# Masked attention, routed experts, rotary attention and an MLP on residual rows

A Trainium2 kernel in raw Bass, and a series of changes to it. Each change is traced through the code, then its result is given.

The kernel runs each NeuronCore engine as its own instruction stream and orders them only by semaphores. Rows stay in `x_sb`; layer 0 attention, the 16 experts behind their gate, layer 1 attention with rotary embedding and a last MLP each normalize rows, multiply on the tensor engine through PSUM and add back into `x_sb`. The experts run in two rounds of `RING` = 8: the sync queue loads token rows into the two halves of `xg`, the tensor engine turns them and multiplies by ring slots of `w1_ring` and `w2_ring`, the scalar engine copies results into `y_sb`, and the sync queue stores them to `expert_out`. The gpsimd queue refills the weight ring and at the end gathers the expert rows back. For layer 1 the scalar and gpsimd engines split queries and keys into three bf16 parts, which the sync queue writes to `parts_d` and loads again, stacked, into `stack`.

## The inputs

The reference program's inputs, by name, type and shape:

~~~text
L0_attn_x: float32 [8, 256, 128]
L0_attn_Wq: float32 [128, 128]
L0_attn_bq: float32 [128]
L0_attn_Wk: float32 [128, 128]
L0_attn_bk: float32 [128]
L0_attn_Wv: float32 [128, 128]
L0_attn_bv: float32 [128]
L0_attn_Wo: float32 [128, 128]
L0_attn_bo: float32 [128]
L0_ffn_gate_w: float32 [16, 128]
L0_ffn_w1: float32 [16, 128, 512]
L0_ffn_w2: float32 [16, 512, 128]
L1_attn_Wq: float32 [128, 128]
L1_attn_bq: float32 [128]
L1_attn_Wk: float32 [128, 128]
L1_attn_bk: float32 [128]
L1_attn_Wv: float32 [128, 128]
L1_attn_bv: float32 [128]
L1_attn_Wo: float32 [128, 128]
L1_attn_bo: float32 [128]
L1_ffn_W1: float32 [128, 512]
L1_ffn_b1: float32 [512]
L1_ffn_W2: float32 [512, 128]
L1_ffn_b2: float32 [128]
~~~

## The kernel

This version passes the check below. Parts that the changes do not touch are left out, as marked.

~~~python
from contextlib import ExitStack
import concourse.bass as bass
from concourse import mybir
F32 = mybir.dt.float32
BF16 = mybir.dt.bfloat16
U32 = mybir.dt.uint32
ALU = mybir.AluOpType
ACT = mybir.ActivationFunctionType
AX_X = mybir.AxisListType.X
P = 128
BATCH, SEQ, DM = 8, 256, 128
HEADS = 16
HD = DM // HEADS
HV = HD + 1
TILES = BATCH * SEQ // P
TOKENS = TILES * P
CH = 4
CHUNKS = TILES // CH
CT = CH * P
KT = SEQ // P
GROUPS = 4
JH = HEADS // GROUPS
ITERS = BATCH * GROUPS
VW = JH * HV
TOPU = 27
ROUNDS = 4
MASKED = 1024.0
SCALE = HD ** -0.5
EPS = 1e-5
NEG = -3.0e38
EXPERTS, HID = 16, 512
HC = HID // P
CAP = 160
CAPH = CAP // 2
SLOTS = EXPERTS * CAP
RING = 8
XB = 4
ER = TILES * EXPERTS
PARTS = 3
STACK = PARTS * PARTS * HD
def build(nc, x, w0, bqk0, bv0, bo0, gate, w1, w2, w5, bqk1, bv1, bo1, ffw1, ffb1, ffw2, ffb2,
          ident_d, neg_ident_d, hmask_d, cos_d, sin_d, triu_d, rev_d, spill_d, out):
    with ExitStack() as ctx:
        def sb(name, shape, dt=F32):
            return ctx.enter_context(nc.sbuf_tensor(name, shape, dt))
        def sem(name):
            return ctx.enter_context(nc.semaphore(name))
        def pair(name):
            return [sem(f"{name}0"), sem(f"{name}1")]
        dispatched = nc.dram_tensor("dispatched", (SLOTS + TOKENS, DM), F32, kind="Internal").ap()
        parts_d = nc.dram_tensor("parts_d", (BATCH, 2, PARTS, HD, HEADS * SEQ), BF16, kind="Internal").ap()
        expert_out = nc.dram_tensor("expert_out", (SLOTS, DM), F32, kind="Internal").ap()
# ... lines 53 to 98 left out
        s_sb = sb("s_sb", [P, 2, 4, SEQ])
        e_sb = sb("e_sb", [P, 2, 4, SEQ])
        pt_sb = sb("pt_sb", [P, 2, 2, KT, SEQ])
        recip = sb("recip", [P, KT, JH])
        hT = sb("hT", [P, 2, HC, CT])
        rope = [e_sb[:].rearrange("p a b n -> p (a b n)").rearrange("p (i j n) -> p i j n", i=2, j=2), rope_t]
        parts = [hT[:, s].rearrange("p c n -> p (c n)").bitcast(BF16).rearrange("p (a i n) -> p a i n", i=2, n=CT) for s in range(2)]
        left = s_sb[:, 0].rearrange("p u n -> p (u n)").rearrange("p (i n) -> p i n", i=2)
        logits = sb("logits", [P, TILES, EXPERTS])
        rt = sb("rt", [P, 4, TILES, EXPERTS])
        mask_b = sb("mask_b", [P, TILES, EXPERTS], BF16)
        rs = sb("rs", [P, 9, TILES])
        slot_idx = sb("slot_idx", [P, TILES], U32)
        back_idx = sb("back_idx", [P, TILES], U32)
        xg = sb("xg", [CAPH, 2, XB * 2, DM])
        y_sb = sb("y_sb", [CAPH, RING, 2, DM])
        ehT = sb("ehT", [P, 2, HC, CAP])
        xeT = sb("xeT", [P, 2, CAP])
        ps = ctx.enter_context(nc.psum_tensor("ps", [P, 8, 512], F32))
        x_in = [sem(f"x_in{c}") for c in range(CHUNKS)]
        consts_in, late_in, route_in, ff_in = sem("consts_in"), sem("late_in"), sem("route_in"), sem("ff_in")
        setup_done = sem("setup_done")
        setup_dve = sem("setup_dve")
        stats_done = sem("stats_done")
        ln_step = sem("ln_step")
        rstd_done = sem("rstd_done")
        normed = sem("normed")
        bias_added = sem("bias_added")
        rows_T = sem("rows_T")
        rowsT_saved = sem("rowsT_saved")
        proj_done = pair("proj_done")
        q_saved, k_saved, v_saved = pair("q_saved"), pair("k_saved"), pair("v_saved")
        rope_in = sem("rope_in")
        rope_step_q, rope_step_k = sem("rope_step_q"), sem("rope_step_k")
        q_staged, v_staged = sem("q_staged"), pair("v_staged")
        scores_done = pair("scores_done")
        k_staged = sem("k_staged")
# ... lines 136 to 145 left out
        pv_done = pair("pv_done")
        ot_saved = pair("ot_saved")
        ctx_T = pair("ctx_T")
        recip_done, ctx_done = pair("recip_done"), pair("ctx_done")
        out_done, res_done = pair("out_done"), pair("res_done")
        logits_done, logits_saved = sem("logits_done"), sem("logits_saved")
        rstep = sem("rstep")
        gate_exp = sem("gate_exp")
        mask_done = sem("mask_done")
        cum_done = sem("cum_done")
        slots_ready = sem("slots_ready")
        zeroed = sem("zeroed")
        scattered = sem("scattered")
        xg_in = [sem(f"xg_in{s}") for s in range(2)]
        w_in = [sem(f"w_in{r}") for r in range(RING)]
        w_again = [sem(f"w_again{r}") for r in range(RING)]
        xe_T, xeT_done = sem("xe_T"), sem("xeT_done")
        eh_done, relu_done = sem("eh_done"), sem("relu_done")
        ey_done, y_saved = sem("ey_done"), sem("y_saved")
        y_out = sem("y_out")
        gathered = [sem(f"gathered{c}") for c in range(CHUNKS)]
        moe_added = sem("moe_added")
        h_done, h_saved_a, h_saved_v = sem("h_done"), sem("h_saved_a"), sem("h_saved_v")
        ff_done, added = sem("ff_done"), sem("added")
        part_made, left_made, parts_out, stack_zeroed, stack_in = (sem(n) for n in (
            "part_made", "left_made", "parts_out", "stack_zeroed", "stack_in"))
        stored = sem("stored")
        block = ctx.enter_context(nc.Block())
        ps_q, ps_k, ps_v, ps_qr, ps_kr = (ps[:, i, :] for i in range(2, 7))
        ps_down = ps[:, 3, :]
        def ps_T(m):
            return ps[:, m % 2, :]
        def ps_qkv0(c):
            own, other = c % 2, 1 - c % 2
            return [ps[:, i, :] for i in ((2, 3, 4) if c == 0 else (other, own, other))]
        def ps_out(L):
            return ps[:, 2 if L else 1, :]
        ps_logits = ps[:, 0, 0:CH * EXPERTS]
        ps_scores0 = ps[:, 2:4, :].rearrange("p a (b n) -> p (a b) n", b=KT)
        def ps_scores(hp):
            return ps[:, 2 * hp:2 * hp + 2, :].rearrange("p a (b n) -> p (a b) n", b=KT)
        ps_o = ps[:, 6, 0:SEQ]
        ps_ctx = ps[:, 7, 0:SEQ]
        def staggered(a, b):
            order = [(a, 0), (a, 1)] + [e for c in range(2, CHUNKS) for e in ((a, c), (b, c - 2))]
            return order + [(b, CHUNKS - 2), (b, CHUNKS - 1)]
# ... lines 192 to 195 left out
        AT = {e: m for m, e in enumerate(IN0 + OUT0 + IN1 + OUT1)}
        LEAD = 3
        OUT_LAG = 3
        OUT_AT = [(c + 1) * ITERS // CHUNKS - 1 + OUT_LAG for c in range(CHUNKS - 1)]
        LOOPS = list(zip([LEAD] + [i + 2 for i in OUT_AT], OUT_AT + [ITERS - 1]))
        NORMS = {"qkv0": 0, "gates": 1, "qkv1": 2, "mlp": 3}
        def mask_unit(engine, hp, u):
            engine.tensor_scalar(mask[:, hp, u, :], s_sb[:, hp, u, :], top[:, hp, u, TOPU - 1:TOPU], peak[:, hp, u:u + 1],
                                 ALU.is_lt, ALU.add).then_inc(masked, 1)
        def rotate(engine, queue, c, j, step, done):
            r = rope[c % 2]
            queue.wait_ge(rope_in, 4 * c + 2 * j + 2)
            for i, f in enumerate((cos_t, sin_t)):
                engine.tensor_tensor(r[:, i, j, :], r[:, i, j, :], f[:], ALU.mult).then_inc(step, 1)
            queue.wait_ge(step, 2 * c + 2)
            engine.tensor_tensor(qk_all[:, j, c * CT:(c + 1) * CT], r[:, 0, j, :], r[:, 1, j, :], ALU.add).then_inc(done, 1)
        @block.sync
        def _(sp):
            rows = x.rearrange("b (t p) d -> p (b t) d", p=P)
            for c in range(CHUNKS):
                sp.dma_start(x_sb[:, c * CH:(c + 1) * CH, :], rows[:, c * CH:(c + 1) * CH, :]).then_inc(x_in[c], 16)
            for dst, src in ((ident[:], ident_d), (neg_ident[:], neg_ident_d), (hmask[:], hmask_d), (wqkvo[0][:], w0), (bqk[0][:], bqk0),
                             (bv_b[0][:], bv0.partition_broadcast(P)), (bo_b[0][:], bo0.partition_broadcast(P))):
                sp.dma_start(dst, src).then_inc(consts_in, 16)
            for dst, src in ((wqkvo[1][:], w5), (bqk[1][:], bqk1), (bv_b[1][:], bv1.partition_broadcast(P)),
                             (bo_b[1][:], bo1.partition_broadcast(P)), (cos_t[:], cos_d), (sin_t[:], sin_d)):
                sp.dma_start(dst, src).then_inc(late_in, 16)
            for dst, src in ((gate_sb[:], gate), (triu[:], triu_d), (rev[:], rev_d), (spill[:], spill_d)):
                sp.dma_start(dst, src).then_inc(route_in, 16)
            for dst, src in ((ffw1_sb[:], ffw1), (ffw2_sb[:], ffw2.rearrange("(c p) d -> p c d", p=P)),
                             (ffb1_sb[:], ffb1), (ffb2_b[:], ffb2.partition_broadcast(P))):
                sp.dma_start(dst, src).then_inc(ff_in, 16)
            for r in range(RING):
                sp.dma_start(w1_ring[:, r], w1[r]).then_inc(w_in[r], 16)
                sp.dma_start(w2_ring[:, r], w2[r].rearrange("(c p) d -> p c d", p=P)).then_inc(w_in[r], 16)
            sp.wait_ge(setup_dve, 2)
            sp.dma_start(dispatched[0:SLOTS, :].rearrange("(a p) d -> p a d", p=P), zero_rows[:].unsqueeze(1).to_broadcast([P, SLOTS // P, DM])).then_inc(zeroed, 16)
            sp.wait_ge(scattered, 16 * TILES)
            def load_rows(i, s):
                e0 = i * RING + s * XB
                sp.dma_start(xg[:, s], dispatched[bass.ds(e0 * CAP, XB * CAP), :].rearrange("(a p) d -> p a d", p=CAPH))\
                    .then_inc(xg_in[s], 16)
            def store_rows(i, r):
                e = i * RING + r
                sp.wait_ge(y_saved, i * RING + r + 1)
                sp.dma_start(expert_out[bass.ds(e * CAP, CAP), :].rearrange("(a p) d -> p a d", p=CAPH), y_sb[:, r])\
                    .then_inc(y_out, 16)
            load_rows(0, 0)
            load_rows(0, 1)
            for r in range(RING):
                store_rows(0, r)
                if r % XB == XB - 1:
                    load_rows(1, r // XB)
            for r in range(RING):
                store_rows(1, r)
            sp.wait_ge(stack_zeroed, 2 * RING)
            for c in range(CHUNKS):
                sp.wait_ge(part_made, PARTS * (c + 1))
                for b in (2 * c, 2 * c + 1):
                    for a in range(PARTS):
                        for i in range(2):
                            sp.dma_start(parts_d[b, i, a].rearrange("d (h t) -> h d t", h=HEADS),
                                         parts[c % 2][:, a, i, b % 2 * SEQ:(b % 2 + 1) * SEQ]).then_inc(parts_out, 16)
                    sp.wait_ge(parts_out, 16 * 2 * PARTS * (b + 1))
                    if b >= 2:
                        sp.wait_ge(scores_done[1], 2 * GROUPS * (b - 1))
                    if b:
                        sp.wait_ge(stack_in, 16 * 4 * b)
                    rows = b % 2 * 2 * HEADS
                    for a in range(PARTS):
                        sp.dma_start(stack[a * STACK // PARTS:(a + 1) * STACK // PARTS, rows:rows + HEADS, :],
                                     parts_d[b, 0, a].unsqueeze(0).to_broadcast([PARTS, HD, HEADS * SEQ])).then_inc(stack_in, 16)
                    sp.dma_start(stack[0:STACK, rows + HEADS:rows + 2 * HEADS, :],
                                 parts_d[b, 1].rearrange("a d n -> (a d) n").unsqueeze(0).to_broadcast([PARTS, PARTS * HD, HEADS * SEQ]))\
                        .then_inc(stack_in, 16)
            with sp.Fori(0, CHUNKS) as c:
                sp.wait_ge(added, c + 1)
                sp.dma_start(out.rearrange("b (t p) d -> p (b t) d", p=P)[:, bass.ds(c * CH, CH), :],
                             x_sb[:, bass.ds(c * CH, CH), :]).then_inc(stored, 16)
            sp.wait_ge(stored, 16 * CHUNKS)
        @block.gpsimd
        def _(pool):
# ... lines 278 to 280 left out
            def rstd(n, c):
                pool.wait_ge(ln_step, (CH + 1) * (n * CHUNKS + c + 1))
                if n == 0 and c == 0:
                    pool.wait_ge(setup_done, 1)
                cs = slice(c * CH, (c + 1) * CH)
                nc.gpsimd.tensor_tensor(ln_rstd[:, cs], ln_ve[:, cs], neg_half[:, cs], ALU.pow).then_inc(rstd_done, 1)
            def add_bias(n, c, bias):
                pool.wait_ge(normed, CH * (n * CHUNKS + c + 1))
                xs = x_sb[:, c * CH:(c + 1) * CH, :]
                nc.gpsimd.tensor_tensor(xs, xs, bias[:].unsqueeze(1).to_broadcast([P, CH, DM]), ALU.add).then_inc(bias_added, 1)
            def spread(dst, i, it, hp):
                b, g = it // GROUPS, it % GROUPS
                src = qk_all[:, i, bass.ds(b * SEQ, SEQ)].unsqueeze(1).to_broadcast([P, 2, SEQ])
                m = hmask[:, bass.ds(g * JH + 2 * hp, 2)].unsqueeze(2).to_broadcast([P, 2, SEQ])
                return nc.gpsimd.tensor_tensor(dst[:, 2 * hp:2 * hp + 2, :], src, m, ALU.mult)
            def stage_q(it, hp):
                if it is not first:
                    pool.wait_ge(scores_done[0], 2 * it + hp - 1)
                spread(q_st, 0, it, hp).then_inc(q_staged, 1)
            def leave(c, a):
                pool.wait_ge(part_made, PARTS * c + a + 1)
                whole = qk_all[:, :, c * CT:(c + 1) * CT] if a == 0 else left
                nc.gpsimd.tensor_tensor(left, whole, parts[c % 2][:, a], ALU.subtract).then_inc(left_made, 1)
            def stage_k(it, hp):
                if it is not first:
                    pool.wait_ge(probs_T[0], 2 * (2 * it + hp - 1))
                spread(k_st, 1, it, hp).then_inc(k_staged, 1)
# ... lines 308 to 327 left out
                def half(it, hp, values, following):
                    if following is not None:
                        stage_q(following, hp)
                    stage_k(it, hp)
                    if values is not None and hp == 0:
                        stage_v(0, values)
                    masks(it, hp)
                def step(it):
                    half(it, 0, it - 1, it + 1)
                    half(it, 1, it - 1, it + 1)
# ... lines 338 to 363 left out
            def serve1():
# ... lines 365 to 368 left out
                for c in range(1, CHUNKS):
# ... lines 370 to 374 left out
                    for t in range(c - 1, CHUNKS if c == CHUNKS - 1 else c):
                        add_bias(2, t, bo_b[1])
                    with pool.Fori(done + PARTS, end) as it:
                        stage_v(1, it - 1)
                    done = end
                stage_v(1, ITERS - 1)
            rstd(0, 0)
            rstd(0, 1)
            pool.wait_ge(consts_in, 16 * 7)
            serve0()
            rstd(1, CHUNKS - 1)
            pool.wait_ge(zeroed, 16)
            pool.wait_ge(slots_ready, 2)
            for t in range(TILES):
                pool.indirect_dma_start(dispatched[:, :], bass.IndirectOffsetOnAxis(slot_idx[:, t:t + 1], 0),
                                        xn_all[:, t, :], None).then_inc(scattered, 16)
            for r in range(RING):
                pool.wait_ge(ey_done, r + 1)
                pool.dma_start(w1_ring[:, r], w1[RING + r]).then_inc(w_again[r], 16)
                pool.dma_start(w2_ring[:, r], w2[RING + r].rearrange("(c p) d -> p c d", p=P)).then_inc(w_again[r], 16)
            pool.wait_ge(y_out, 16 * EXPERTS)
            pool.wait_ge(scattered, 16 * TILES)
            for c in range(CHUNKS + 1):
                if c < CHUNKS:
                    for t in range(c * CH, (c + 1) * CH):
                        pool.indirect_dma_start(xn_all[:, t, :], None, expert_out[:, :],
                                                bass.IndirectOffsetOnAxis(back_idx[:, t:t + 1], 0)).then_inc(gathered[c], 16)
                if c:
                    rstd(2, c - 1)
            pool.wait_ge(late_in, 16 * 6)
            for c in range(CHUNKS):
                rotate(nc.gpsimd, pool, c, 0, rope_step_q, q_saved[1])
                if c == 0:
                    for a in range(PARTS - 1):
                        leave(0, a)
            serve1()
            pool.wait_ge(ff_in, 16 * 4)
            for c in range(CHUNKS):
                rstd(3, c)
# ... lines 414 to 417 left out
        def _(act):
            def save_rowsT(use, c):
                m = AT[use, c]
                act.wait_ge(rows_T, m + 1)
                nc.scalar.activation(rowsT[:, m % 2, :], ps_T(m), ACT.Copy).then_inc(rowsT_saved, 1)
            def save_q(c):
                act.wait_ge(proj_done[0], 3 * c + 1)
                nc.scalar.activation(qk_all[:, 0, c * CT:(c + 1) * CT], ps_qkv0(c)[0], ACT.Identity, bias=bqk[0][:, 0:1]).then_inc(q_saved[0], 1)
            def save_rope(c):
                if c >= 2:
                    act.wait_ge(q_saved[1], c - 1)
                    act.wait_ge(k_saved[1], c - 1)
                for n, (i, j, p) in enumerate(((0, 0, ps_q), (1, 0, ps_qr), (0, 1, ps_k), (1, 1, ps_kr))):
                    act.wait_ge(proj_done[1], 5 * c + 1 + n)
                    nc.scalar.activation(rope[c % 2][:, i, j, :], p, ACT.Identity, bias=bqk[1][:, 2 * i + j:2 * i + j + 1]).then_inc(rope_in, 1)
            def part(c, a):
                if a == 0:
                    act.wait_ge(q_saved[1], c + 1)
                    act.wait_ge(k_saved[1], c + 1)
                    if c >= 2:
                        act.wait_ge(parts_out, 16 * 4 * PARTS * (c - 1))
                else:
                    act.wait_ge(left_made, (PARTS - 1) * c + a)
                whole = qk_all[:, :, c * CT:(c + 1) * CT] if a == 0 else left
                nc.scalar.activation(parts[c % 2][:, a], whole, ACT.Copy).then_inc(part_made, 1)
            def save_logits(c):
                act.wait_ge(logits_done, c + 1)
                nc.scalar.activation(logits[:, c * CH:(c + 1) * CH, :], ps_logits.rearrange("p (t e) -> p t e", e=EXPERTS),
                                     ACT.Copy).then_inc(logits_saved, 1)
            def save_hidden(c):
                for i in range(2):
                    act.wait_ge(h_done, HC * c + i + 1)
                    nc.scalar.activation(hT[:, c % 2, i, :], ps[:, 4 + i, :], ACT.Relu, bias=ffb1_sb[:, i:i + 1]).then_inc(h_saved_a, 1)
            def walk(entries):
                for (use, c), following in zip(entries, entries[1:] + [None]):
                    if following:
                        save_rowsT(*following)
                    if use == "mlp":
                        save_hidden(c)
# ... lines 457 to 465 left out
            def save_scores(it, hp):
                act.wait_ge(scores_done[0], 2 * it + hp + 1)
                if it is not first:
                    act.wait_ge(masked, 4 * (2 * it + hp - 1))
                nc.scalar.activation(s_sb[:, hp], ps_scores0, ACT.Copy).then_inc(scores_saved, 1)
            def top_exps(it, hp):
                n = 2 * it + hp
                for jj in range(2):
                    act.wait_ge(probs_T[0], 2 * n + jj + 1)
                    if it is not first:
                        act.wait_ge(pv_done[0], n - 1)
                    nc.scalar.activation(pt_sb[:, hp, jj].rearrange("p a n -> p (a n)"), ps[:, 4 + jj, :], ACT.Exp, scale=SCALE)\
                        .then_inc(pt_done[0], 1)
            def attention0():
                second = 1
                def first_half(it):
                    save_scores(it, 0)
                    if it is not first:
                        top_exps(it - 1, 0)
                    if it is not first and it is not second:
                        save_ot(0, it - 2)
                def second_half(it):
                    save_scores(it, 1)
                    if it is not first:
                        top_exps(it - 1, 1)
# ... lines 491 to 512 left out
            def save_pt(it, hp):
                n = 2 * it + hp
                act.wait_ge(probs_T[1], 2 * n + 1)
                if it is not first:
                    act.wait_ge(pv_done[1], n - 1)
                nc.scalar.activation(pt_sb[:, hp, 0].rearrange("p a n -> p (a n)"), ps[:, 4, :], ACT.Copy).then_inc(pt_done[1], 1)
            def save_ot(L, it):
                act.wait_ge(pv_done[L], 2 * it + 2)
                if it is not first:
                    act.wait_ge(ctx_T[L], it)
                nc.scalar.activation(ot_sb[:], ps_o, ACT.Copy).then_inc(ot_saved[L], 1)
            first = 0
            def attention1():
# ... lines 526 to 536 left out
                for c in range(1, CHUNKS):
                    for a in range(PARTS):
                        step(done + a, done + a - 1, done + a - 2)
                        part(c, a)
                    end = ITERS if c == CHUNKS - 1 else c * ITERS // CHUNKS
                    with act.Fori(done + PARTS, end) as it:
                        step(it, it - 1, it - 2)
                    done = end
                save_ot(1, ITERS - 2)
                save_rowsT("out1", 0)
                save_pt(ITERS - 1, 1)
                save_rowsT("out1", 1)
                save_ot(1, ITERS - 1)
            act.wait_ge(setup_done, 1)
            nc.scalar.activation(warm[:], neg_half[:, 0:1], ACT.Exp)
            act.wait_ge(consts_in, 16 * 7)
            save_rowsT("qkv0", 0)
            save_q(0)
            attention0()
            save_rowsT("out0", CHUNKS - 1)
            save_rowsT("gates", CHUNKS - 1)
            save_logits(CHUNKS - 1)
            act.wait_ge(rstep, 2)
            nc.scalar.activation(rt[:, 1], rt[:, 0], ACT.Exp).then_inc(gate_exp, 1)
            def save_y(e):
                act.wait_ge(ey_done, e + 1)
                if e >= RING:
                    act.wait_ge(y_out, 16 * (e - RING + 1))
                nc.scalar.activation(y_sb[:, e % RING].rearrange("p a d -> p (a d)"),
                                     ps[0:CAPH, 6 + e % 2, 0:2 * DM], ACT.Copy).then_inc(y_saved, 1)
            for e in range(EXPERTS):
                act.wait_ge(xe_T, e + 1)
                if e >= 2:
                    act.wait_ge(eh_done, 2 * (e - 2) + 2)
                nc.scalar.activation(xeT[:, e % 2, :], ps[:, e % 2, 0:CAP], ACT.Copy).then_inc(xeT_done, 1)
                if e >= 2:
                    save_y(e - 2)
            save_y(EXPERTS - 2)
            save_y(EXPERTS - 1)
            act.wait_ge(late_in, 16 * 6)
            save_rowsT("qkv1", 0)
            save_rope(0)
            save_rowsT("qkv1", 1)
            save_rowsT("qkv1", 2)
            part(0, 0)
            save_rope(1)
            part(0, 1)
            save_rowsT("qkv1", 3)
            save_rope(2)
            part(0, 2)
            save_rope(3)
            act.wait_ge(q_saved[1], 3)
            act.wait_ge(k_saved[1], 3)
            attention1()
            act.wait_ge(ff_in, 16 * 4)
            walk(OUT1[1:])
        @block.tensor
        def _(pe):
            first = 0
            def turn_rows(use, c):
# ... lines 597 to 603 left out
                for t in range(CH):
                    mm = nc.tensor.transpose(ps_T(m)[:, t * P:(t + 1) * P], xn_all[:, c * CH + t, :], ident[:])
                mm.then_inc(rows_T, 1)
            def qkv(L, c, rT, tile):
                w = wqkvo[L]
# ... lines 609 to 611 left out
                q, k, v = (ps_q, ps_k, ps_v) if L else ps_qkv0(c)
                nc.tensor.matmul(q, w[:, 0, :], rT, start=True, stop=True).then_inc(proj_done[L], 1)
                if L == 1:
                    nc.tensor.matmul(ps_qr, w[:, 4, :], rT, start=True, stop=True).then_inc(proj_done[L], 1)
                nc.tensor.matmul(k, w[:, 1, :], rT, start=True, stop=True).then_inc(proj_done[L], 1)
                if L == 1:
                    nc.tensor.matmul(ps_kr, w[:, 5, :], rT, start=True, stop=True).then_inc(proj_done[L], 1)
                if L == 0 and c:
                    pe.wait_ge(q_saved[0], c + 1)
                for t in range(CH):
                    mm = nc.tensor.matmul(v[:, t * P:(t + 1) * P], tile(t), w[:, 2, :], start=True, stop=True)
                mm.then_inc(proj_done[L], 1)
            def project(L, c, tile):
                if L and c:
                    pe.wait_ge(res_done[1], c)
                for t in range(CH):
                    mm = nc.tensor.matmul(ps_out(L)[:, t * P:(t + 1) * P], tile(t), wqkvo[L][:, 3, :], start=True, stop=True)
                mm.then_inc(out_done[L], 1)
            def gates(c, tile):
                for t in range(CH):
                    mm = nc.tensor.matmul(ps_logits[:, t * EXPERTS:(t + 1) * EXPERTS], tile(t), gate_sb[:], start=True, stop=True)
                mm.then_inc(logits_done, 1)
            def beside(use, c):
                if use == "qkv0":
# ... lines 636 to 645 left out
            def mlp(c, rT):
                for i in range(HC):
                    if c:
                        pe.wait_ge(h_saved_a if i < 2 else h_saved_v, 2 * c)
                    nc.tensor.matmul(ps[:, 4 + i, :], ffw1_sb[:, i * P:(i + 1) * P], rT, start=True, stop=True).then_inc(h_done, 1)
                if c:
                    mlp_down(c - 1)
                if c == CHUNKS - 1:
                    mlp_down(c)
            def mlp_down(c):
# ... lines 656 to 659 left out
                for t in range(CH):
                    for i in range(HC):
                        mm = nc.tensor.matmul(ps_down[:, t * P:(t + 1) * P], hT[:, c % 2, i, t * P:(t + 1) * P], ffw2_sb[:, i, :],
                                              start=(i == 0), stop=(i == HC - 1))
                mm.then_inc(ff_done, 1)
            def product(use, c):
                m = AT[use, c]
                pe.wait_ge(rowsT_saved, m + 1)
                rT = rowsT[:, m % 2, :]
                def tile(t):
                    return rT[:, t * P:(t + 1) * P]
# ... lines 671 to 678 left out
            def walk(entries):
                for e, following in zip(entries, entries[1:] + [None]):
                    if following:
                        turn_rows(*following)
                    product(*e)
            def scores(L, it, hp):
# ... lines 685 to 696 left out
                for jj in range(2):
# ... lines 698 to 702 left out
                    for qt in range(KT):
                        mm = nc.tensor.matmul(dst[:, 2 * jj + qt, :], q[:, qt * P:(qt + 1) * P], k, start=True, stop=True)
                mm.then_inc(scores_done[L], 1)
            def masked_scores(it, hp):
                n = 2 * it + hp
                b = it // GROUPS
                pe.wait_ge(k_staged, n + 1)
                for jj in range(2):
# ... lines 711 to 713 left out
                    for kt in range(KT):
# ... lines 715 to 717 left out
                        for qt in range(KT):
                            mm = nc.tensor.matmul(out[:, qt * P:(qt + 1) * P], mask[:, hp, 2 * jj + qt, kt * P:(kt + 1) * P], neg_ident[:],
                                                  start=False, stop=(qt == KT - 1), skip_group_check=True)
                    mm.then_inc(probs_T[0], 1)
            def turn(it, hp):
                n = 2 * it + hp
                for jj in range(2):
# ... lines 725 to 727 left out
                    for kt in range(KT):
                        for qt in range(KT):
                            mm = nc.tensor.transpose(ps[:, 4 + jj, kt * SEQ + qt * P:kt * SEQ + (qt + 1) * P],
                                                     e_sb[:, hp, 2 * jj + qt, kt * P:(kt + 1) * P], ident[:])
                    mm.then_inc(probs_T[1], 1)
            def sum_values(L, it, hp):
                n = 2 * it + hp
# ... lines 735 to 743 left out
                for kt in range(KT):
                    for jj in range(2):
                        j = 2 * hp + jj
                        mm = nc.tensor.matmul(ps_o[32 * j:32 * j + 32, :], v_st[:, kt, j, :], pt_sb[:, hp, jj, kt, :],
                                              start=(kt == 0), stop=(kt == KT - 1), skip_group_check=True)
                mm.then_inc(pv_done[L], 1)
            def turn_back(L, it):
                pe.wait_ge(ot_saved[L], it + 1)
                if it is not first:
                    pe.wait_ge(ctx_done[L], it)
                for qt in range(KT):
                    mm = nc.tensor.transpose(ps_ctx[:, qt * P:(qt + 1) * P], ot_sb[:, qt * P:(qt + 1) * P], ident[:])
                mm.then_inc(ctx_T[L], 1)
            def attention0():
                second = 1
                def first_half(it):
                    scores(0, it, 0)
                    masked_scores(it - 1, 0)
                    if it is not second:
                        sum_values(0, it - 2, 1)
# ... lines 764 to 802 left out
                def first_step(it):
                    scores(1, it, 1)
                    turn(it - 1, 1)
                    if it is not second:
                        turn_back(1, it - 2)
                    sum_values(1, it - 1, 0)
                def second_step(it):
                    if it is not last:
                        scores(1, it + 1, 0)
                    if it is not first:
                        sum_values(1, it - 1, 1)
                    turn(it, 0)
# ... lines 815 to 844 left out
            for t in range(1, TILES):
                mm = nc.tensor.matmul(ps[:, 6, t * EXPERTS:ER], ones_b[:], flat[:, 0:ER - t * EXPERTS], start=False,
                                      stop=(t == TILES - 1), skip_group_check=True)
            mm.then_inc(cum_done, 1)
            def expert_rows(e):
                s = (e // XB) % 2
                pe.wait_ge(xg_in[s], 16 * (e // RING + 1))
                if e >= 2:
                    pe.wait_ge(xeT_done, e - 1)
                for a in range(2):
                    mm = nc.tensor.transpose(ps[:, e % 2, a * CAPH:(a + 1) * CAPH], xg[:, s, 2 * (e % XB) + a, :], ident[0:CAPH, 0:CAPH])
                mm.then_inc(xe_T, 1)
            def expert_up(e):
                r = e % RING
                pe.wait_ge(w_in[r] if e < RING else w_again[r], 32)
                pe.wait_ge(xeT_done, e + 1)
                if e >= 2:
                    pe.wait_ge(relu_done, 2 * (e - 2) + 2)
                for bank in range(2):
                    for i in range(2):
                        c = 2 * bank + i
                        mm = nc.tensor.matmul(ps[:, 2 + 2 * (e % 2) + bank, i * CAP:(i + 1) * CAP],
                                              w1_ring[:, r, c * P:(c + 1) * P], xeT[:, e % 2, :], start=True, stop=True)
                    mm.then_inc(eh_done, 1)
            def expert_down(e):
                pe.wait_ge(relu_done, 2 * e + 2)
                if e >= 2:
                    pe.wait_ge(y_saved, e - 1)
                for a in range(2):
                    for c in range(HC):
                        mm = nc.tensor.matmul(ps[0:CAPH, 6 + e % 2, a * DM:(a + 1) * DM], ehT[:, e % 2, c, a * CAPH:(a + 1) * CAPH],
                                              w2_ring[:, e % RING, c, :], start=(c == 0), stop=(c == HC - 1))
                mm.then_inc(ey_done, 1)
            pe.wait_ge(logits_saved, CHUNKS)
            pe.wait_ge(slots_ready, 2)
            expert_rows(0)
            for e in range(EXPERTS):
                if e + 1 < EXPERTS:
                    expert_rows(e + 1)
                expert_up(e)
                if e:
                    expert_down(e - 1)
            expert_down(EXPERTS - 1)
            pe.wait_ge(relu_done, 2 * EXPERTS)
            pe.wait_ge(y_saved, EXPERTS)
            pe.wait_ge(late_in, 16 * 6)
            turn_rows("qkv1", 0)
            product("qkv1", 0)
            turn_rows("qkv1", 1)
            turn_rows("qkv1", 2)
            product("qkv1", 1)
            turn_rows("qkv1", 3)
            product("qkv1", 2)
            product("qkv1", 3)
            pe.wait_ge(rope_in, 4 * CHUNKS)
            pe.wait_ge(v_saved[1], TILES)
            attention1()
            pe.wait_ge(ff_in, 16 * 4)
            walk(OUT1[1:])
        @block.vector
        def _(dve):
            first = 0
# ... lines 907 to 916 left out
            def normalize(n, c):
                dve.wait_ge(rstd_done, n * CHUNKS + c + 1)
                for t in range(c * CH, (c + 1) * CH):
                    nc.vector.tensor_scalar(xn_all[:, t, :], x_sb[:, t, :], ln_mv[:, t, 0:1], ln_rstd[:, t:t + 1],
                                            ALU.subtract, ALU.mult).then_inc(normed, 1)
            def save_v(L, c, count):
                dve.wait_ge(proj_done[L], count)
                v = ps_v if L else ps_qkv0(c)[2]
                for t in range(CH):
                    dst = v_all[:, c * CH + t].rearrange("p g (j d) -> p g j d", d=HV)[:, :, :, 0:HD]
                    nc.vector.tensor_tensor(dst, v[:, t * P:(t + 1) * P].rearrange("p (g j d) -> p g j d", g=GROUPS, j=JH),
                                            bv_b[L][:].rearrange("p (g j d) -> p g j d", g=GROUPS, j=JH), ALU.add).then_inc(v_saved[L], 1)
            def save_kv0(c):
                dve.wait_ge(proj_done[0], 3 * c + 2)
                nc.vector.tensor_scalar(qk_all[:, 1, c * CT:(c + 1) * CT], ps_qkv0(c)[1], bqk[0][:, 1:2], None, ALU.add).then_inc(k_saved[0], 1)
                save_v(0, c, 3 * c + 3)
            def save_kv1(c):
                save_v(1, c, 5 * c + 5)
                rotate(nc.vector, dve, c, 1, rope_step_k, k_saved[1])
# ... lines 936 to 962 left out
            def max_half(it, hp):
                s = ps_scores(hp)
                dve.wait_ge(scores_done[1], 2 * it + hp + 1)
                nc.vector.tensor_reduce(row_max[:, :, hp], s, AX_X, ALU.max).then_inc(max_done, 1)
                dve.wait_ge(max_done, 2 * it + hp + 1)
                nc.vector.tensor_scalar(negm[:, hp, :], row_max[:, :, hp], -SCALE, None, ALU.mult).then_inc(neg_done, 1)
            def reciprocals(L, it):
                dve.wait_ge(ctx_T[L], it + 1)
                v = ps_ctx.rearrange("p (q j d) -> p q j d", q=KT, j=JH)
                nc.vector.reciprocal(recip[:], v[:, :, :, HD]).then_inc(recip_done[L], 1)
            def contexts(L, it):
                b, g = it // GROUPS, it % GROUPS
                v = ps_ctx.rearrange("p (q j d) -> p q j d", q=KT, j=JH)
                dve.wait_ge(recip_done[L], it + 1)
                dst = xn_all[:, bass.ds(b * KT, KT), bass.ds(g * JH * HD, JH * HD)].rearrange("p q (j d) -> p q j d", d=HD)
                nc.vector.tensor_tensor(dst, v[:, :, :, 0:HD], recip[:].unsqueeze(3).to_broadcast([P, KT, JH, HD]), ALU.mult)\
                    .then_inc(ctx_done[L], 1)
# ... lines 980 to 989 left out
                def step(it):
                    top_half(it, 0)
                    reciprocals(0, it - OUT_LAG)
                    top_half(it, 1, it - OUT_LAG)
# ... lines 994 to 1012 left out
            def save_pt(it, hp):
                n = 2 * it + hp
                dve.wait_ge(probs_T[1], 2 * n + 2)
                if it is not first:
                    dve.wait_ge(pv_done[1], n - 1)
                nc.vector.tensor_copy(pt_sb[:, hp, 1].rearrange("p a n -> p (a n)"), ps[:, 5, :]).then_inc(pt_done_v, 1)
            def attention1():
                max_half(first, 0)
# ... lines 1021 to 1038 left out
            def add_attention(L, c):
                dve.wait_ge(bias_added, (L * CHUNKS) + c + 1)
                dve.wait_ge(out_done[L], c + 1)
                xs = x_sb[:, c * CH:(c + 1) * CH, :]
                nc.vector.tensor_tensor(xs, xs, ps_out(L).rearrange("p (t d) -> p t d", d=DM), ALU.add).then_inc(res_done[L], 1)
                dve.wait_ge(res_done[L], c + 1)
                row_stats(2 * L + 1, c)
# ... lines 1046 to 1060 left out
            def step(ins):
                ins.then_inc(rstep, 1)
                steps[0] += 1
                dve.wait_ge(rstep, steps[0])
            def col(a):
                return a.unsqueeze(2).to_broadcast([P, TILES, EXPERTS])
# ... lines 1067 to 1089 left out
            def clear_slot(e):
                dve.wait_ge(ey_done, e + 1)
                for w in (w1_ring, w2_ring):
                    nc.vector.memset(w[STACK // 32 * 32:P, e % RING], 0.0).then_inc(stack_zeroed, 1)
            for e in range(EXPERTS):
                for bank in range(2):
                    dve.wait_ge(eh_done, 2 * e + bank + 1)
                    if e >= 2:
                        dve.wait_ge(ey_done, e - 1)
                    nc.vector.tensor_scalar(ehT[:, e % 2, 2 * bank:2 * bank + 2, :].rearrange("p c n -> p (c n)"),
                                            ps[:, 2 + 2 * (e % 2) + bank, 0:2 * CAP], 0.0, None, ALU.max).then_inc(relu_done, 1)
                if e >= RING + 2:
                    clear_slot(e - 2)
            clear_slot(EXPERTS - 2)
            clear_slot(EXPERTS - 1)
            def add_moe(c):
                dve.wait_ge(gathered[c], 16 * CH)
                for t in range(c * CH, (c + 1) * CH):
                    nc.vector.scalar_tensor_tensor(out=x_sb[:, t, :], in0=xn_all[:, t, :], scalar=weight[:, t:t + 1], in1=x_sb[:, t, :],
                                                   op0=ALU.mult, op1=ALU.add).then_inc(moe_added, 1)
                dve.wait_ge(moe_added, CH * (c + 1))
                row_stats(2, c)
# ... lines 1112 to 1122 left out
            def save_hidden(c):
                for i in range(2, HC):
                    dve.wait_ge(h_done, HC * c + i + 1)
                    nc.vector.tensor_scalar(hT[:, c % 2, i, :], ps[:, 4 + i, :], ffb1_sb[:, i:i + 1], 0.0, ALU.add, ALU.max).then_inc(h_saved_v, 1)
            def add_mlp(c):
                dve.wait_ge(bias_added, 2 * CHUNKS + c + 1)
                dve.wait_ge(ff_done, c + 1)
                xs = x_sb[:, c * CH:(c + 1) * CH, :]
                nc.vector.tensor_tensor(xs, xs, ps_down.rearrange("p (t d) -> p t d", d=DM), ALU.add).then_inc(added, 1)
            for c in range(CHUNKS + 3):
                if 1 <= c <= CHUNKS:
# ... lines 1134 to 1140 left out
def kernel(**inputs):
# ... lines 1142 to 1147 left out
    def columns(*rows):
        return np.ascontiguousarray(np.stack(rows, axis=1))
    d = np.arange(DM) % HD
    inv_freq = (f32(1.0) / f32(10000.0) ** (np.arange(0, HD, 2, dtype=f32) / f32(HD))).astype(f32)
    angle = (inv_freq[d % (HD // 2)][:, None] * np.tile(np.arange(SEQ, dtype=f32), CT // SEQ)[None, :]).astype(f32)
# ... lines 1153 to 1182 left out
    args = {k: nc.dram_tensor(f"in_{k}", v.shape, F32, kind="ExternalInput").ap() for k, v in arrays.items()}
    out = nc.dram_tensor("out_0", (BATCH, SEQ, DM), F32, kind="ExternalOutput").ap()
# ... lines 1185 to 1188 left out
~~~

## The check

Each version is built for the chip and then run in the instruction-level simulator with its race detector on. The run must end, and the outputs must be finite and agree with the reference within bounds. A version can fail by a data race (a PSUM bank conflict among them), a semaphore race, a deadlock, NaN or inf, wrong values, a read of memory that it has not written, or a refusal by the build. The simulator fills memory that was never written with NaN and refuses most reads of bytes that still belong to an earlier tile.

## Change 1, to the kernel above

~~~diff
--- before.py
+++ after.py
@@ -114,6 +114,7 @@
         y_sb = sb("y_sb", [CAPH, RING, 2, DM])
         ehT = sb("ehT", [P, 2, HC, CAP])
         xeT = sb("xeT", [P, 2, CAP])
+        yT = sb("yT", [P, 2, CAP])
         ps = ctx.enter_context(nc.psum_tensor("ps", [P, 8, 512], F32))
         x_in = [sem(f"x_in{c}") for c in range(CHUNKS)]
         consts_in, late_in, route_in, ff_in = sem("consts_in"), sem("late_in"), sem("route_in"), sem("ff_in")
@@ -161,7 +162,8 @@
         w_again = [sem(f"w_again{r}") for r in range(RING)]
         xe_T, xeT_done = sem("xe_T"), sem("xeT_done")
         eh_done, relu_done = sem("eh_done"), sem("relu_done")
-        ey_done, y_saved = sem("ey_done"), sem("y_saved")
+        ey_done, yT_saved = sem("ey_done"), sem("yT_saved")
+        y_turned, y_saved = sem("y_turned"), sem("y_saved")
         y_out = sem("y_out")
         gathered = [sem(f"gathered{c}") for c in range(CHUNKS)]
         moe_added = sem("moe_added")
@@ -244,7 +246,8 @@
             load_rows(0, 1)
             for r in range(RING):
                 store_rows(0, r)
-                if r % XB == XB - 1:
+                if r % XB == XB - 2:
+                    sp.wait_ge(xe_T, r + 2)
                     load_rows(1, r // XB)
             for r in range(RING):
                 store_rows(1, r)
@@ -558,8 +561,13 @@
             save_logits(CHUNKS - 1)
             act.wait_ge(rstep, 2)
             nc.scalar.activation(rt[:, 1], rt[:, 0], ACT.Exp).then_inc(gate_exp, 1)
+            def save_yT(e):
+                act.wait_ge(ey_done, e + 1)
+                if e >= 2:
+                    act.wait_ge(y_turned, e - 1)
+                nc.scalar.activation(yT[:, e % 2, :], ps[:, 6 + e % 2, 2 * DM:2 * DM + CAP], ACT.Copy).then_inc(yT_saved, 1)
             def save_y(e):
-                act.wait_ge(ey_done, e + 1)
+                act.wait_ge(y_turned, e + 1)
                 if e >= RING:
                     act.wait_ge(y_out, 16 * (e - RING + 1))
                 nc.scalar.activation(y_sb[:, e % RING].rearrange("p a d -> p (a d)"),
@@ -570,7 +578,12 @@
                     act.wait_ge(eh_done, 2 * (e - 2) + 2)
                 nc.scalar.activation(xeT[:, e % 2, :], ps[:, e % 2, 0:CAP], ACT.Copy).then_inc(xeT_done, 1)
                 if e >= 2:
-                    save_y(e - 2)
+                    save_yT(e - 2)
+                if e >= 3:
+                    save_y(e - 3)
+            save_yT(EXPERTS - 2)
+            save_y(EXPERTS - 3)
+            save_yT(EXPERTS - 1)
             save_y(EXPERTS - 2)
             save_y(EXPERTS - 1)
             act.wait_ge(late_in, 16 * 6)
@@ -870,11 +883,15 @@
                 pe.wait_ge(relu_done, 2 * e + 2)
                 if e >= 2:
                     pe.wait_ge(y_saved, e - 1)
+                for c in range(HC):
+                    mm = nc.tensor.matmul(ps[:, 6 + e % 2, 2 * DM:2 * DM + CAP], w2_ring[:, e % RING, c, :], ehT[:, e % 2, c, :],
+                                          start=(c == 0), stop=(c == HC - 1))
+                mm.then_inc(ey_done, 1)
+            def expert_back(e):
+                pe.wait_ge(yT_saved, e + 1)
                 for a in range(2):
-                    for c in range(HC):
-                        mm = nc.tensor.matmul(ps[0:CAPH, 6 + e % 2, a * DM:(a + 1) * DM], ehT[:, e % 2, c, a * CAPH:(a + 1) * CAPH],
-                                              w2_ring[:, e % RING, c, :], start=(c == 0), stop=(c == HC - 1))
-                mm.then_inc(ey_done, 1)
+                    mm = nc.tensor.transpose(ps[0:CAPH, 6 + e % 2, a * DM:(a + 1) * DM], yT[:, e % 2, a * CAPH:(a + 1) * CAPH], ident[:])
+                mm.then_inc(y_turned, 1)
             pe.wait_ge(logits_saved, CHUNKS)
             pe.wait_ge(slots_ready, 2)
             expert_rows(0)
@@ -884,7 +901,11 @@
                 expert_up(e)
                 if e:
                     expert_down(e - 1)
+                if e >= 2:
+                    expert_back(e - 2)
             expert_down(EXPERTS - 1)
+            expert_back(EXPERTS - 2)
+            expert_back(EXPERTS - 1)
             pe.wait_ge(relu_done, 2 * EXPERTS)
             pe.wait_ge(y_saved, EXPERTS)
             pe.wait_ge(late_in, 16 * 6)
~~~

The change computes each expert's down-projection transposed, copies it into `yT`, turns it back in `expert_back`, and issues the second round of `load_rows` one store earlier behind a wait on `xe_T`. Two things are to be checked: whether `y_out` at `save_y`'s threshold proves that the store from that `y_sb` slot has finished, and whether `xe_T` at `r + 2` covers every transpose reading the reloaded `xg` half.

`save_y(15)` waits for `16 * (e - RING + 1)` = 128 and then overwrites slot 7, which `store_rows(0, 7)` reads. By then `save_y(8)` to `save_y(14)` have raised `y_saved` to 15, so fifteen stores can be in issue, worth 240. The Trainium skill's page "DMA: Bandwidth & Descriptors" says a DMA's 16 arrive as +1 from engines that finish independently, each landing after that engine's earlier writes. The reload of half 1 stands between `store_rows(0, 6)` and `store_rows(0, 7)`, so `xg_in[1]` at 32, needed by `expert_rows(12)`, vouches for experts 0 to 6, a count of 112. With one engine late on expert 7, the other 15 can add 8 each: 112 + 120 passes 128 while slot 7 is still being read.

For `xe_T` the thresholds are 4 at r = 2 and 8 at r = 6. Half 0 feeds experts 0 to 3 and half 1 experts 4 to 7; each `expert_rows` raises `xe_T` on its last transpose, and these complete in program order. That place holds; `y_out` at 128 does not identify its store.

Verdict: it fails with a semaphore race.

Result: the version failed with a semaphore race.

~~~text
SemaphoreRace: Activation (I-1972) waits for semaphore $197 y_out >= 128, which can be met by SP (I-117) (incremented it to 128) and also by SP (I-131) (incremented it to 240): on hardware the wait may pass after either.
~~~

## Change 2, to the kernel above

~~~diff
--- before.py
+++ after.py
@@ -250,9 +250,9 @@
                 store_rows(1, r)
             sp.wait_ge(stack_zeroed, 2 * RING)
             for c in range(CHUNKS):
-                sp.wait_ge(part_made, PARTS * (c + 1))
                 for b in (2 * c, 2 * c + 1):
                     for a in range(PARTS):
+                        sp.wait_ge(part_made, PARTS * c + a + 1)
                         for i in range(2):
                             sp.dma_start(parts_d[b, i, a].rearrange("d (h t) -> h d t", h=HEADS),
                                          parts[c % 2][:, a, i, b % 2 * SEQ:(b % 2 + 1) * SEQ]).then_inc(parts_out, 16)
~~~

The change replaces the sync queue's one wait per chunk for all parts by a wait on `part_made` before each part's stores to `parts_d`. Two things are to be checked: whether `PARTS * c + a + 1` is reached only after `part(c, a)` has written `parts[c % 2][:, a]`, and whether the `parts_out` counts still cover every store before `stack` is loaded and `parts[c % 2]` is rewritten.

`part(c, a)` writes `parts[c % 2][:, a]`, and that same activation carries `.then_inc(part_made, 1)`. The printed calls run `part(0, 0)`, `part(0, 1)`, `part(0, 2)`, then a = 0, 1, 2 for each c from 1 to 3, so part (c, a) is increment 3c + a + 1. The Trainium skill's page "PSUM — Partial Sum Buffer" says the scalar queue is strict FIFO and an engine-attached update fires on completion. The wait therefore passes after that part is written, and later parts of chunk c write other slices. For the chunk's second b the counts are already met.

Each b issues 3 × 2 stores of 16, which is 96, and the queue waits for `16 * 2 * PARTS * (b + 1)`, the sum of everything issued, before the `stack` loads and the next b. No later store can stand in for a missing one. `part(c, 0)` with c >= 2 waits for 192(c - 1), the full sum through chunk c - 2, the previous user of that half. Parts 1 and 2 follow it on the same queue.

Verdict: it passes the check.

Result: the version passed the check.

## Change 3, to the kernel above

~~~diff
--- before.py
+++ after.py
@@ -114,6 +114,7 @@
         y_sb = sb("y_sb", [CAPH, RING, 2, DM])
         ehT = sb("ehT", [P, 2, HC, CAP])
         xeT = sb("xeT", [P, 2, CAP])
+        yT = sb("yT", [P, 2, CAP])
         ps = ctx.enter_context(nc.psum_tensor("ps", [P, 8, 512], F32))
         x_in = [sem(f"x_in{c}") for c in range(CHUNKS)]
         consts_in, late_in, route_in, ff_in = sem("consts_in"), sem("late_in"), sem("route_in"), sem("ff_in")
@@ -161,7 +162,8 @@
         w_again = [sem(f"w_again{r}") for r in range(RING)]
         xe_T, xeT_done = sem("xe_T"), sem("xeT_done")
         eh_done, relu_done = sem("eh_done"), sem("relu_done")
-        ey_done, y_saved = sem("ey_done"), sem("y_saved")
+        ey_done, yT_saved = sem("ey_done"), sem("yT_saved")
+        y_turned, y_saved = sem("y_turned"), sem("y_saved")
         y_out = sem("y_out")
         gathered = [sem(f"gathered{c}") for c in range(CHUNKS)]
         moe_added = sem("moe_added")
@@ -244,8 +246,10 @@
             load_rows(0, 1)
             for r in range(RING):
                 store_rows(0, r)
-                if r % XB == XB - 1:
+                if r % XB == XB - 2:
+                    sp.wait_ge(xe_T, r + 2)
                     load_rows(1, r // XB)
+                store_rows(0, r)
             for r in range(RING):
                 store_rows(1, r)
             sp.wait_ge(stack_zeroed, 2 * RING)
@@ -558,8 +562,13 @@
             save_logits(CHUNKS - 1)
             act.wait_ge(rstep, 2)
             nc.scalar.activation(rt[:, 1], rt[:, 0], ACT.Exp).then_inc(gate_exp, 1)
+            def save_yT(e):
+                act.wait_ge(ey_done, e + 1)
+                if e >= 2:
+                    act.wait_ge(y_turned, e - 1)
+                nc.scalar.activation(yT[:, e % 2, :], ps[:, 6 + e % 2, 2 * DM:2 * DM + CAP], ACT.Copy).then_inc(yT_saved, 1)
             def save_y(e):
-                act.wait_ge(ey_done, e + 1)
+                act.wait_ge(y_turned, e + 1)
                 if e >= RING:
                     act.wait_ge(y_out, 16 * (e - RING + 1))
                 nc.scalar.activation(y_sb[:, e % RING].rearrange("p a d -> p (a d)"),
@@ -570,7 +579,12 @@
                     act.wait_ge(eh_done, 2 * (e - 2) + 2)
                 nc.scalar.activation(xeT[:, e % 2, :], ps[:, e % 2, 0:CAP], ACT.Copy).then_inc(xeT_done, 1)
                 if e >= 2:
-                    save_y(e - 2)
+                    save_yT(e - 2)
+                if e >= 3:
+                    save_y(e - 3)
+            save_yT(EXPERTS - 2)
+            save_y(EXPERTS - 3)
+            save_yT(EXPERTS - 1)
             save_y(EXPERTS - 2)
             save_y(EXPERTS - 1)
             act.wait_ge(late_in, 16 * 6)
@@ -870,11 +884,15 @@
                 pe.wait_ge(relu_done, 2 * e + 2)
                 if e >= 2:
                     pe.wait_ge(y_saved, e - 1)
+                for c in range(HC):
+                    mm = nc.tensor.matmul(ps[:, 6 + e % 2, 2 * DM:2 * DM + CAP], w2_ring[:, e % RING, c, :], ehT[:, e % 2, c, :],
+                                          start=(c == 0), stop=(c == HC - 1))
+                mm.then_inc(ey_done, 1)
+            def expert_back(e):
+                pe.wait_ge(yT_saved, e + 1)
                 for a in range(2):
-                    for c in range(HC):
-                        mm = nc.tensor.matmul(ps[0:CAPH, 6 + e % 2, a * DM:(a + 1) * DM], ehT[:, e % 2, c, a * CAPH:(a + 1) * CAPH],
-                                              w2_ring[:, e % RING, c, :], start=(c == 0), stop=(c == HC - 1))
-                mm.then_inc(ey_done, 1)
+                    mm = nc.tensor.transpose(ps[0:CAPH, 6 + e % 2, a * DM:(a + 1) * DM], yT[:, e % 2, a * CAPH:(a + 1) * CAPH], ident[:])
+                mm.then_inc(y_turned, 1)
             pe.wait_ge(logits_saved, CHUNKS)
             pe.wait_ge(slots_ready, 2)
             expert_rows(0)
@@ -884,7 +902,11 @@
                 expert_up(e)
                 if e:
                     expert_down(e - 1)
+                if e >= 2:
+                    expert_back(e - 2)
             expert_down(EXPERTS - 1)
+            expert_back(EXPERTS - 2)
+            expert_back(EXPERTS - 1)
             pe.wait_ge(relu_done, 2 * EXPERTS)
             pe.wait_ge(y_saved, EXPERTS)
             pe.wait_ge(late_in, 16 * 6)
~~~

The change computes each expert's down-projection transposed through `yT` and `expert_back`, and in the first store loop places `store_rows(0, r)` both before and after the `load_rows` condition. Two things are to be checked: whether the `y_out` thresholds in `save_y` and on the gpsimd queue match the stores issued, and whether `xe_T` at `r + 2` covers every transpose reading the reloaded `xg` half.

Each `store_rows` adds 16 to `y_out`. The first loop now issues 16 stores and the second 8, so the total is 384. The gpsimd queue still waits for `16 * EXPERTS` = 256, which the sixteen stores of experts 0 to 7 reach with none from experts 8 to 15. The thresholds no longer match the stores.

The `xe_T` waits are 4 at r = 2 and 8 at r = 6; half 0 feeds experts 0 to 3, half 1 experts 4 to 7, and transposes complete in program order. That place holds.

An earlier fault stands at r = 0. The load condition is false there, so two `store_rows(0, 0)` follow each other. Both wait only for `y_saved` at 1, and both write rows 0 to 159 of `expert_out`. The Trainium skill's page "DMA: Bandwidth & Descriptors" says two DMAs on one engine and queue are not ordered in their writes without a wait on the first's semaphore, so this is a write-write race. Both copy the same slot contents, so a chip would keep right bytes here; the short count of 256 would harm it.

Verdict: it fails with a data race.

Result: the version failed with a data race.

~~~text
RaceCondition: Single-core race (core 0)
WRITE(expert_out) without proper synchronization with prior op WRITE(expert_out) that updates y_out to 16, but this WRITE only waited on y_out >= 0. Both are SDMA packets (numbered per (queue, engine) ring, over the whole run, in the order their producers registered them): prior is packets on HWDGE queue of SP (qSPDynamicHW) engines 0,1,2,3,4,5,6,7,8,9,10,11,12,13,14,15 (#44 on engine 0); current is packets on HWDGE queue of SP (qSPDynamicHW) engines 0,1,2,3,4,5,6,7,8,9,10,11,12,13,14,15 (#45 on engine 0): same ring (engine 0), but no packet from #44 up to (not including) #45 carries DMB or WB [cut]
[cut]
~~~
